# Graph attention with masked column softmax, residual add and layer norm

A Trainium2 kernel in raw Bass, and a series of changes to it. Each change is traced through the code, then its result is given.

The kernel runs eight batches of sixteen steps, with a prologue of nine steps at `b = -1`, and works ahead of each step by `CAST`, `TURN`, `RECT`, `SCORE` and `SPLIT` tiles. SP loads adjacency chunks, `x` tiles and residual rows; Pool casts adjacency into `mask`, adds `si` into `score` and adds rows; PE transposes, projects and accumulates into four `main` banks. ScalarE forms the rectified scores, exponentials and high halves of the fp16 splits, and VectorE forms row maxima, low halves, running sums in `acc` and layer-norm statistics. Buffers such as `adj_sb`, `mask`, `score` and `xstat` rotate over two or four slots. In the steps, order between engines comes from counting semaphores through `wait(eng, s, b, per_batch, count)`, which awaits `b * per_batch + count` and emits nothing where that is a constant of zero or less.

## The reference

~~~python
import numpy as np
import jax
import jax.numpy as jnp
def _softmax(x, axis=-1):
    return jax.nn.softmax(x, axis=axis)
def _gelu(x):
    return jax.nn.gelu(x, approximate=True)
def _silu(x):
    return jax.nn.silu(x)
def _sigmoid(x):
    return jax.nn.sigmoid(x)
def _layernorm(x, axis=-1, eps=1e-5):
    m = jnp.mean(x, axis=axis, keepdims=True)
    v = jnp.var(x, axis=axis, keepdims=True)
    return (x - m) / jnp.sqrt(v + eps)
def _scatter_add(tgt, idx, src, axis=0):
    return tgt.at[idx].add(src)
def _segment_sum(src, seg, n):
    return jax.ops.segment_sum(src, seg, n)
kernel_name = 'mk_adj_resnorm_d1_adj_512_8ec49c'
def setup_inputs(seed: int = 0):
    np.random.seed(seed)
    _w = jnp.asarray
    def _rec_inputs():
        import jax
        import jax.numpy as jnp
        _gk = jax.random.key(seed)
        x = -0.0002928 + 1 * jax.random.normal(jax.random.fold_in(_gk, 1), (8, 2048, 512), jnp.float32)
        _a = jax.random.bernoulli(jax.random.fold_in(_gk, 2), 0.00390625, (8, 2048, 2048))
        adj = _a.astype(jnp.int32)
        return x, adj
    x, adj = _rec_inputs()
    def _L0_gnn_setup():
        import jax, jax.numpy as jnp
        import numpy as np
        ALPHA = 0.2
        def _leaky(x):
            return jnp.where(x >= 0, x, ALPHA * x)
        key = jax.random.key(seed)
        k1, k2, k3, k4 = jax.random.split(key, 4)
        B, N, F_in, F_out = (4, 2048, 512, 512)
        h = jax.random.normal(k1, (B, N, F_in), dtype=jnp.float32)
        W = jax.random.normal(k2, (F_in, F_out), dtype=jnp.float32) * 0.05
        a = jax.random.normal(k3, (2 * F_out, 1), dtype=jnp.float32) * 0.05
        adj = jax.random.randint(k4, (B, N, N), 0, 2, dtype=jnp.int32)
        return {'h': h, 'W': W, 'a': a, 'adj': adj}
    _L0_gnn_all = _L0_gnn_setup()
    _L0_gnn_in = {k: v for k, v in _L0_gnn_all.items() if k in ('W', 'a', )}
    del _L0_gnn_all
    return {
        "x": x,
        "adj": adj,
        "L0_gnn_W": _L0_gnn_in["W"],
        "L0_gnn_a": _L0_gnn_in["a"],
    }
def reference(x, adj, L0_gnn_W, L0_gnn_a):
    import jax
    import jax.numpy as jnp
    def _L0_gnn_ref(h, W, a, adj):
        import jax, jax.numpy as jnp
        import numpy as np
        ALPHA = 0.2
        def _leaky(x):
            return jnp.where(x >= 0, x, ALPHA * x)
        F_out = W.shape[1]
        Wh = jnp.matmul(h, W)
        Wh_sg = jax.lax.stop_gradient(Wh)
        a1 = a[:F_out, 0]
        a2 = a[F_out:, 0]
        s_i = Wh_sg @ a1
        s_j = Wh_sg @ a2
        e = _leaky(s_i[:, :, None] + s_j[:, None, :])
        e = jnp.where(adj > 0, e, jnp.float32(-9000000000000000.0))
        attention = jax.nn.softmax(e, axis=1)
        h_prime = jnp.einsum('bij,bjf->bif', attention, Wh)
        return _leaky(h_prime)
    x = _layernorm(x + _L0_gnn_ref(x, L0_gnn_W, L0_gnn_a, adj), axis=-1)
    return x
_drawn_inputs = setup_inputs
def setup_inputs(seed=0):
    import zlib
    import numpy as np
    out = dict(_drawn_inputs(seed))
    spreads = {}
    factors = {}
    for name, (base, spread) in spreads.items():
        noise = np.random.default_rng([zlib.crc32(name.encode()), seed]).standard_normal(out[name].shape)
        drawn = base * np.exp(spread * noise) if base else spread * noise
        out[name] = jnp.asarray(drawn.astype(out[name].dtype))
    for name, factor in factors.items():
        out[name] = (out[name] * factor).astype(out[name].dtype)
    return out
~~~

## The kernel

This version passes the check below.

~~~python
import concourse.bass as bass
from concourse import mybir
from contextlib import ExitStack
def graph_attention_resnorm(nc, x, adj, w, a, out):
    f32, f16, bf16, i32 = mybir.dt.float32, mybir.dt.float16, mybir.dt.bfloat16, mybir.dt.int32
    ALU, ACT, AX = mybir.AluOpType, mybir.ActivationFunctionType, mybir.AxisListType
    P = 128
    B, N, D = x.shape
    KT = D // P
    STEPS = N // P
    GT = 4
    GROUPS = STEPS // GT
    IT = STEPS // GT
    PAIR = 2
    CHUNKS = 4
    CR = STEPS // CHUNKS
    CS = CHUNKS // PAIR
    XS = 2
    RING = 4
    ALPHA = 0.2
    EPS = 1e-5
    RISE = 1 / ALPHA - 1
    MASKED = -float(2 ** 53)
    SHIFT = 10.0
    TOP = float(2 ** 14)
    TINY = 1e-30
    CAST, TURN, RECT, SCORE, SPLIT = 8, 6, 6, 5, 4
    x_rows = x.rearrange("b (t p) d -> b t p d", p=P)
    out_rows = out.rearrange("b (t p) d -> b p t d", p=P)
    adj_rows = adj.rearrange("b (t p) j -> b p t j", p=P)
    w_rows = w.rearrange("(t p) f -> p t f", p=P)
    a_rows = a.rearrange("(s f) o -> s (f o)", s=2)
    ctx = ExitStack()
    with ctx:
        def sb(name, shape, dt=f32):
            return ctx.enter_context(nc.sbuf_tensor(name, shape, dt))
        def pb(name, shape, dt=f32):
            return ctx.enter_context(nc.psum_tensor(name, shape, dt))
        def sem(name):
            return ctx.enter_context(nc.semaphore(name))
        adj_sb = sb("adj_sb", [P, RING, CR, PAIR * P], i32)
        mask = sb("mask", [P, 2, STEPS, PAIR * P], bf16)
        score = sb("score", [P, 2, N])
        prob_hi = sb("prob_hi", [P, 2 * GT, N], f16)
        prob_lo = sb("prob_lo", [P, 2 * GT, N], f16)
        val_hi = sb("val_hi", [P, 2 * GT, D], f16)
        val_lo = sb("val_lo", [P, 2 * GT, D], f16)
        acc = sb("acc", [P, STEPS, D])
        x_sb = sb("x_sb", [P, 2, D])
        xstat = sb("xstat", [P, 2, D])
        xres = sb("xres", [P, 2, D])
        hrect = sb("hrect", [P, 2, D])
        xt_hi = sb("xt_hi", [P, 2, KT * P], f16)
        xt_lo = sb("xt_lo", [P, 2, KT * P], f16)
        w_hi = sb("w_hi", [P, KT, D], f16)
        w_lo = sb("w_lo", [P, KT, D], f16)
        wa = sb("wa", [P, 2, D])
        si = sb("si", [P, N])
        si_next = sb("si_next", [P, N])
        diag = sb("diag", [P, GT, P])
        ident = sb("ident", [P, P])
        ident_b = sb("ident_b", [P, P], bf16)
        ones = sb("ones", [P, P])
        junk_d = sb("junk_d", [P, 2, D], bf16)
        junk_a = sb("junk_a", [P, 2, D], bf16)
        s1 = sb("s1", [P, STEPS])
        s2_next = sb("s2_next", [P, STEPS])
        s2 = sb("s2", [P, STEPS])
        l1 = sb("l1", [P, STEPS])
        small = sb("small", [P, 16])
        l1max, xmax, xinv, xscale_next, unscale_next = (small[:, c:c + 1] for c in range(5))
        xscale, unscale_cur, unscale_neg, unscale_pos = (small[:, c:c + 1] for c in range(5, 9))
        wmax, wtop, winv, wscale, wunit = (small[:, c:c + 1] for c in range(9, 14))
        peak = sb("peak", [P, 2])
        negm = sb("negm", [P, 2])
        colsum = sb("colsum", [P, 2])
        inv = sb("inv", [P, 2])
        wacol = sb("wacol", [P, 2 * KT])
        bn = sb("bn", [P, IT, 6])
        mv = sb("mv", [P, IT, 2])
        vareps = sb("vareps", [P, IT])
        rstd = sb("rstd", [P, IT])
        half = sb("half", [P, IT])
        w_sb = acc[:, 0:KT, :]
        w_scaled = acc[:, KT:2 * KT, :]
        a_sb = acc[:, 2 * KT:2 * KT + 2, :]
        turned = pb("turned", [P, N], bf16)
        proj = pb("proj", [P, D])
        aux = pb("aux", [P, D])
        main = [pb(f"main{k}", [P, D]) for k in range(IT)]
        start_in = sem("start_in")
        adj_in = [sem(f"adj_in{k}") for k in range(RING)]
        x_in = [sem(f"x_in{k}") for k in range(2)]
        xstat_in = [sem(f"xstat_in{k}") for k in range(2)]
        xres_in = [sem(f"xres_in{k}") for k in range(2)]
        stored = [sem(f"stored{k}") for k in range(GT)]
        const_made = sem("const_made")
        setup_vec = sem("setup_vec")
        wa_part = sem("wa_part")
        setup_act = sem("setup_act")
        setup_pe = sem("setup_pe")
        cast_done = sem("cast_done")
        turn_done = sem("turn_done")
        score_done = sem("score_done")
        rect_done = sem("rect_done")
        leaky_done = sem("leaky_done")
        negm_done = sem("negm_done")
        exp_done = sem("exp_done")
        phi_done = sem("phi_done")
        plo_done = sem("plo_done")
        inv_done = sem("inv_done")
        xt_done = sem("xt_done")
        xhi_done = sem("xhi_done")
        xlo_done = sem("xlo_done")
        proj_done = sem("proj_done")
        vhi_done = sem("vhi_done")
        vlo_done = sem("vlo_done")
        main_done = sem("main_done")
        freed_act = sem("freed_act")
        freed_vec = sem("freed_vec")
        hrect_done = sem("hrect_done")
        hscaled_done = sem("hscaled_done")
        hleaky_done = sem("hleaky_done")
        resid_done = sem("resid_done")
        bn_part = sem("bn_part")
        bn_done = sem("bn_done")
        rstd_part = sem("rstd_part")
        rstd_done = sem("rstd_done")
        norm_done = sem("norm_done")
        sums_vec = sem("sums_vec")
        sums_act = sem("sums_act")
        diag_done = sem("diag_done")
        spread_done = sem("spread_done")
        spread_read = sem("spread_read")
        scale_part = sem("scale_part")
        scale_done = sem("scale_done")
        switched = sem("switched")
        unscale_done = sem("unscale_done")
        passed = sem("passed")
        block = ctx.enter_context(nc.Block())
        def wait(eng, s, b, per_batch, count):
            v = b * per_batch + count
            if not isinstance(v, int) or v > 0:
                eng.wait_ge(s, v)
        def part(eng):
            eng.sem_inc(passed, 1)
        def real(b, l, ahead):
            return not isinstance(b, int) or 0 <= STEPS * b + l + ahead < STEPS * B
        def run(eng, step):
            for l in range(STEPS - CAST - 1, STEPS):
                step(-1, l)
            with eng.Fori(0, B - 1) as b:
                for l in range(STEPS):
                    step(b, l)
            for l in range(STEPS):
                step(B - 1, l)
        def place(b, l):
            return b + l // STEPS, l % STEPS
        @block.sync
        def _(sp):
            sp.dma_start(w_sb, w_rows).then_inc(start_in, 16)
            sp.dma_start(a_sb, a_rows.rearrange("s (o f) -> o s f", o=1).to_broadcast([P, 2, D])).then_inc(start_in, 16)
            def load_stat(b, t):
                wait(sp, sums_vec, b, 2 * STEPS, 2 * (t - 1))
                part(sp)
                wait(sp, sums_act, b, STEPS, t - 1)
                part(sp)
                sp.dma_start(xstat[:, t % 2, :], x_rows[b, t, :, :]).then_inc(xstat_in[t % 2], 16)
            def step(b, l):
                if b != B - 1 if isinstance(b, int) else True:
                    if not isinstance(b, int) and l < STEPS // XS or (isinstance(b, int) and b >= 0 and l < STEPS // XS):
                        for t in range(XS * l, XS * l + XS):
                            load_stat(b + 1, t)
                if real(b, l, CAST + 1):
                    pb_, pt = place(b, l + CAST + 1)
                    for c in range(CS):
                        k = CS * pt + c
                        r, ck = pt // PAIR, CS * (pt % PAIR) + c
                        wait(sp, cast_done, pb_, CS * STEPS, k - RING + 1)
                        part(sp)
                        sp.dma_start(
                            adj_sb[:, k % RING, :, :],
                            adj_rows[pb_, :, CR * ck:CR * ck + CR, r * PAIR * P:(r + 1) * PAIR * P],
                        ).then_inc(adj_in[k % RING], 16)
                if real(b, l, TURN):
                    pb_, pt = place(b, l + TURN)
                    wait(sp, xt_done, pb_, STEPS, pt - 1)
                    part(sp)
                    sp.dma_start(x_sb[:, pt % 2, :], x_rows[pb_, pt, :, :]).then_inc(x_in[pt % 2], 16)
                if isinstance(b, int) and b < 0:
                    return
                if l >= STEPS - GT:
                    t = l - (STEPS - GT)
                    for it in range(IT * t, IT * t + IT):
                        wait(sp, resid_done, b, STEPS, max(it - 1, 0))
                        part(sp)
                        sp.dma_start(xres[:, it % 2, :], x_rows[b, it, :, :]).then_inc(xres_in[it % 2], 16)
                    if t:
                        store(b, t - 1)
                    if t == GT - 1:
                        store(b, t)
            def store(b, t):
                wait(sp, norm_done, b, STEPS, IT * t + IT)
                part(sp)
                sp.dma_start(out_rows[b, :, IT * t:IT * t + IT, :], acc[:, IT * t:IT * t + IT, :]).then_inc(stored[t], 16)
            for t in range(STEPS):
                load_stat(0, t)
            run(sp, step)
            for t in range(GT):
                sp.wait_ge(stored[t], 16 * B)
        @block.gpsimd
        def _(pool):
            nc.gpsimd.memset(ident[:, :], 0.0).then_inc(const_made, 1)
            nc.gpsimd.memset(ones[:, :], 1.0).then_inc(const_made, 1)
            nc.gpsimd.memset(half[:, :], -0.5).then_inc(const_made, 1)
            pool.wait_ge(const_made, 3)
            nc.gpsimd.affine_select(out=ident[:, :], in_=ident[:, :], compare_op=ALU.not_equal, fill=1.0,
                                    base=0, pattern=[[-1, P]], channel_multiplier=1).then_inc(const_made, 1)
            pool.wait_ge(const_made, 4)
            nc.gpsimd.tensor_copy(ident_b[:, :], ident[:, :]).then_inc(const_made, 1)
            def step(b, l):
                if real(b, l, CAST):
                    pb_, pt = place(b, l + CAST)
                    r = pt // PAIR
                    wait(pool, turn_done, pb_, STEPS, PAIR * (r - 1))
                    for c in range(CS):
                        k = CS * pt + c
                        ck = CS * (pt % PAIR) + c
                        wait(pool, adj_in[k % RING], pb_, 16 * CS * STEPS // RING, 16 * (k // RING + 1))
                        part(pool)
                        nc.gpsimd.tensor_scalar(mask[:, r % 2, CR * ck:CR * ck + CR, :], adj_sb[:, k % RING, :, :],
                                                0.0, MASKED, ALU.is_le, ALU.mult).then_inc(cast_done, 1)
                if real(b, l, RECT):
                    pb_, pt = place(b, l + RECT)
                    wait(pool, rect_done, pb_, STEPS, pt + 1)
                    nc.gpsimd.tensor_tensor(score[:, pt % 2, :], score[:, pt % 2, :], si[:, :], ALU.add).then_inc(leaky_done, 1)
                if isinstance(b, int) and b < 0:
                    return
                if l >= STEPS - GT:
                    t = l - (STEPS - GT)
                    if t:
                        deviations(b, t - 1)
                    for it in range(IT * t, IT * t + IT):
                        wait(pool, hscaled_done, b, STEPS, it + 1)
                        nc.gpsimd.tensor_tensor(acc[:, it, :], acc[:, it, :], hrect[:, it % 2, :], ALU.add).then_inc(hleaky_done, 1)
                        wait(pool, hleaky_done, b, STEPS, it + 1)
                        wait(pool, xres_in[it % 2], b, 16 * STEPS // 2, 16 * (it // 2 + 1))
                        nc.gpsimd.tensor_tensor(acc[:, it, :], acc[:, it, :], xres[:, it % 2, :], ALU.add).then_inc(resid_done, 1)
                    if t == GT - 1:
                        deviations(b, t)
            def deviations(b, t):
                wait(pool, bn_done, b, GT, t + 1)
                part(pool)
                nc.gpsimd.tensor_scalar(vareps[:, :], mv[:, :, 1], EPS, None, ALU.add).then_inc(rstd_part, 1)
                wait(pool, rstd_part, b, GT, t + 1)
                wait(pool, norm_done, b, STEPS, IT * t)
                nc.gpsimd.tensor_tensor(rstd[:, :], vareps[:, :], half[:, :], ALU.pow).then_inc(rstd_done, 1)
            run(pool, step)
        @block.scalar
        def _(act):
            act.wait_ge(setup_vec, 7)
            nc.scalar.activation(w_scaled, w_sb, ACT.Copy, scale=wscale).then_inc(setup_act, 1)
            act.wait_ge(setup_act, 1)
            nc.scalar.activation(w_hi[:, :, :], w_scaled, ACT.Copy).then_inc(setup_act, 1)
            for s in range(2):
                act.wait_ge(setup_pe, 2 + s)
                nc.scalar.activation(wa[:, s, :], aux[:, :], ACT.Copy).then_inc(setup_act, 1)
            def sum_tile(b, t):
                wait(act, xstat_in[t % 2], b, 16 * STEPS // 2, 16 * (t // 2 + 1))
                wait(act, sums_act, b, STEPS, t - 1)
                nc.scalar.activation(junk_a[:, t % 2, :], xstat[:, t % 2, :], ACT.Abs, accum_out=l1[:, t:t + 1]).then_inc(sums_act, 1)
            def diagonals(b, k):
                wait(act, sums_vec, b, 2 * STEPS, 2 * (GT * k + GT))
                for t in range(GT):
                    last = nc.scalar.activation(diag[:, t, :], ident[:, :], ACT.Copy, scale=s1[:, GT * k + t:GT * k + t + 1])
                last.then_inc(diag_done, 1)
            def take_spread(b, k):
                wait(act, spread_done, b, GROUPS + 1, k + 1)
                nc.scalar.activation(si_next[:, GT * P * k:GT * P * (k + 1)], aux[:, :], ACT.Copy).then_inc(spread_read, 1)
            def diagonal_of_max(b):
                wait(act, scale_part, b, 4, 1)
                nc.scalar.activation(diag[:, 0, :], ident[:, :], ACT.Copy, scale=l1max).then_inc(diag_done, 1)
            def rectify(b, l):
                pb_, pt = place(b, l + RECT)
                wait(act, plo_done, pb_, STEPS, pt - 1)
                wait(act, switched, pb_, 1, 1)
                nc.scalar.activation(score[:, pt % 2, :], si[:, :], ACT.Relu, bias=s2[:, pt:pt + 1],
                                     scale=RISE).then_inc(rect_done, 1)
            def exponential(b, l):
                pb_, pt = place(b, l + SCORE)
                q = pt % 2
                wait(act, score_done, pb_, STEPS, pt + 1)
                nc.scalar.activation(negm[:, q:q + 1], peak[:, q:q + 1], ACT.Copy, scale=-1.0, bias=SHIFT).then_inc(negm_done, 1)
                wait(act, negm_done, pb_, STEPS, pt + 1)
                wait(act, inv_done, pb_, STEPS, pt - 1)
                nc.scalar.activation(score[:, q, :], score[:, q, :], ACT.Exp, bias=negm[:, q:q + 1],
                                     accum_out=colsum[:, q:q + 1]).then_inc(exp_done, 1)
            def split_prob(b, l):
                pb_, pt = place(b, l + SPLIT)
                wait(act, exp_done, pb_, STEPS, pt + 1)
                wait(act, main_done, pb_, IT * STEPS, IT * GT * (pt // GT - 1))
                nc.scalar.activation(prob_hi[:, pt % (2 * GT), :], score[:, pt % 2, :], ACT.Copy).then_inc(phi_done, 1)
            def split_value(b, l):
                pb_, pt = place(b, l + SPLIT)
                wait(act, inv_done, pb_, STEPS, pt + 1)
                wait(act, proj_done, pb_, STEPS, pt + 1)
                nc.scalar.activation(val_hi[:, pt % (2 * GT), :], proj[:, :], ACT.Copy,
                                     scale=inv[:, pt % 2:pt % 2 + 1]).then_inc(vhi_done, 1)
            def split_x(b, l):
                pb_, pt = place(b, l + SCORE)
                wait(act, xt_done, pb_, STEPS, pt + 1)
                wait(act, proj_done, pb_, STEPS, pt - 1)
                nc.scalar.activation(xt_hi[:, pt % 2, :], aux[:, :], ACT.Copy, scale=xscale).then_inc(xhi_done, 1)
            def keep_first(b, it):
                wait(act, main_done, b, IT * STEPS, it + 1)
                wait(act, stored[it // IT], b, 16, 0)
                nc.scalar.activation(acc[:, it, :], main[it % IT][:, :], ACT.Copy).then_inc(freed_act, 1)
            def scale_rows(b, it):
                wait(act, freed_vec, b, (GROUPS - 1) * STEPS, IT + (GROUPS - 2) * STEPS + it + 1)
                wait(act, hleaky_done, b, STEPS, max(it - 1, 0))
                if it == 0:
                    wait(act, unscale_done, b, 1, 1)
                nc.scalar.activation(hrect[:, it % 2, :], acc[:, it, :], ACT.Relu, scale=unscale_pos).then_inc(hrect_done, 1)
                wait(act, hrect_done, b, STEPS, it + 1)
                nc.scalar.activation(acc[:, it, :], acc[:, it, :], ACT.Copy, scale=unscale_neg).then_inc(hscaled_done, 1)
            def step(b, l):
                before = isinstance(b, int) and b < 0
                follows = not isinstance(b, int) or 0 <= b < B - 1
                g, t = l // GT, l % GT
                def rows(k):
                    if before:
                        return
                    if g == 0:
                        keep_first(b, IT * t + k)
                    if g == GROUPS - 1:
                        scale_rows(b, IT * t + k)
                if real(b, l, SPLIT):
                    split_prob(b, l)
                rows(0)
                if real(b, l, SPLIT):
                    split_value(b, l)
                if real(b, l, SCORE):
                    exponential(b, l)
                rows(1)
                if follows and l < STEPS // XS:
                    for q in range(XS * l, XS * l + XS):
                        sum_tile(b + 1, q)
                if follows and l % 2 == 0 and 2 <= l <= 2 * GROUPS:
                    take_spread(b + 1, l // 2 - 1)
                if real(b, l, SCORE):
                    split_x(b, l)
                if real(b, l, RECT):
                    rectify(b, l)
                rows(2)
                if follows and l % 2 == 1 and l < 2 * GROUPS:
                    diagonals(b + 1, l // 2)
                if follows and l == 2 * GROUPS:
                    diagonal_of_max(b + 1)
                rows(3)
            for t in range(STEPS):
                sum_tile(0, t)
            for k in range(GROUPS):
                diagonals(0, k)
                take_spread(0, k)
            diagonal_of_max(0)
            run(act, step)
        @block.tensor
        def _(pe):
            def spread(n):
                return nc.tensor.matmul(aux[:, 0:n], ones[:, :], diag[:, 0:n // P, :], start=True, stop=True)
            pe.wait_ge(const_made, 5)
            pe.wait_ge(setup_vec, 2)
            spread(P).then_inc(setup_pe, 1)
            for s in range(2):
                pe.wait_ge(setup_vec, 8 + s)
                if s:
                    pe.wait_ge(setup_act, 2 + s)
                spread(KT * P).then_inc(setup_pe, 1)
            pe.wait_ge(setup_act, 4)
            def spread_sums(b, k):
                wait(pe, diag_done, b, GROUPS + 1, k + 1)
                spread(P if k == GROUPS else GT * P).then_inc(spread_done, 1)
            def turn_mask(b, l):
                pb_, pt = place(b, l + TURN)
                wait(pe, cast_done, pb_, CS * STEPS, CHUNKS * (pt // PAIR + 1))
                wait(pe, score_done, pb_, STEPS, pt)
                c = (pt % PAIR) * P
                for i in range(STEPS):
                    last = nc.tensor.transpose(turned[:, i * P:(i + 1) * P], mask[:, (pt // PAIR) % 2, i, c:c + P], ident_b[:, :])
                last.then_inc(turn_done, 1)
            def turn_x(b, l):
                pb_, pt = place(b, l + SCORE)
                wait(pe, x_in[pt % 2], pb_, 16 * STEPS // 2, 16 * (pt // 2 + 1))
                wait(pe, xlo_done, pb_, STEPS, pt)
                for k in range(KT):
                    last = nc.tensor.transpose(aux[:, k * P:(k + 1) * P], x_sb[:, pt % 2, k * P:(k + 1) * P], ident[:, :])
                last.then_inc(xt_done, 1)
            def project(b, l):
                pb_, pt = place(b, l + SPLIT)
                wait(pe, xlo_done, pb_, STEPS, pt + 1)
                wait(pe, vlo_done, pb_, STEPS, pt)
                terms = [(xt_hi, w_hi), (xt_hi, w_lo), (xt_lo, w_hi)]
                for k in range(KT):
                    for n, (l_, r_) in enumerate(terms):
                        last = nc.tensor.matmul(proj[:, :], l_[:, pt % 2, k * P:(k + 1) * P], r_[:, k, :],
                                                start=(k == 0 and n == 0), stop=(k == KT - 1 and n == 2))
                last.then_inc(proj_done, 1)
            def rows(b, l, k):
                g, t = l // GT, l % GT
                it = IT * t + k
                first = 2 * GT * 0 + GT * (g % 2)
                if g == 0 and t == 0:
                    wait(pe, freed_vec, b, (GROUPS - 1) * STEPS, k + 1)
                elif g == 0 or (g == 1 and t == 0):
                    wait(pe, freed_act, b, STEPS, IT * l + k - IT + 1)
                else:
                    wait(pe, freed_vec, b, (GROUPS - 1) * STEPS, IT + IT * l + k - IT + 1 - STEPS)
                for j in range(GT):
                    if it == 0:
                        wait(pe, plo_done, b, STEPS, GT * g + j + 1)
                        wait(pe, vlo_done, b, STEPS, GT * g + j + 1)
                    ph = prob_hi[:, first + j, it * P:(it + 1) * P]
                    pl = prob_lo[:, first + j, it * P:(it + 1) * P]
                    nc.tensor.matmul(main[k][:, :], ph, val_hi[:, first + j, :], start=(j == 0), stop=False)
                    nc.tensor.matmul(main[k][:, :], ph, val_lo[:, first + j, :], start=False, stop=False)
                    last = nc.tensor.matmul(main[k][:, :], pl, val_hi[:, first + j, :], start=False, stop=(j == GT - 1))
                last.then_inc(main_done, 1)
            def step(b, l):
                before = isinstance(b, int) and b < 0
                follows = not isinstance(b, int) or 0 <= b < B - 1
                if real(b, l, SPLIT):
                    project(b, l)
                if follows and l % 2 == 0 and 2 <= l <= 2 * GROUPS:
                    spread_sums(b + 1, l // 2 - 1)
                if not before:
                    rows(b, l, 0)
                if follows and l == 2 * GROUPS + 1:
                    spread_sums(b + 1, GROUPS)
                if real(b, l, TURN):
                    turn_mask(b, l)
                if not before:
                    rows(b, l, 1)
                if follows and l % 2 == 0 and 2 <= l <= 2 * GROUPS:
                    wait(pe, spread_read, b + 1, GROUPS + 1, l // 2)
                if follows and l == 2 * GROUPS + 1:
                    wait(pe, spread_read, b + 1, GROUPS + 1, GROUPS + 1)
                if real(b, l, SCORE):
                    turn_x(b, l)
                if not before:
                    rows(b, l, 2)
                    rows(b, l, 3)
            for k in range(GROUPS + 1):
                spread_sums(0, k)
                wait(pe, spread_read, 0, GROUPS + 1, k + 1)
            run(pe, step)
        @block.vector
        def _(dve):
            dve.sem_inc(freed_vec, IT)
            dve.wait_ge(start_in, 32)
            nc.vector.tensor_reduce(wmax, w_sb, AX.XY, ALU.max, apply_absolute_value=True).then_inc(setup_vec, 1)
            dve.wait_ge(const_made, 5)
            dve.wait_ge(setup_vec, 1)
            nc.vector.tensor_scalar(diag[:, 0, :], ident[:, :], wmax, None, ALU.mult).then_inc(setup_vec, 1)
            dve.wait_ge(setup_pe, 1)
            nc.vector.reduce_max(wtop, aux[:, 0:P], AX.X).then_inc(setup_vec, 1)
            dve.wait_ge(setup_vec, 3)
            nc.vector.tensor_scalar(wtop, wtop, TINY, None, ALU.max).then_inc(setup_vec, 1)
            dve.wait_ge(setup_vec, 4)
            nc.vector.tensor_scalar(wunit, wtop, 1.0 / TOP ** 2, None, ALU.mult).then_inc(setup_vec, 1)
            nc.vector.reciprocal(winv, wtop).then_inc(setup_vec, 1)
            dve.wait_ge(setup_vec, 6)
            nc.vector.tensor_scalar(wscale, winv, TOP, None, ALU.mult).then_inc(setup_vec, 1)
            for s in range(2):
                for k in range(KT):
                    wait(dve, wa_part, 0, 0, s * KT + k - 1)
                    nc.vector.tensor_tensor_reduce(
                        out=junk_d[:, k % 2, :], in0=w_sb[:, k, :], in1=a_sb[:, s, :], scale=1.0, scalar=0.0,
                        op0=ALU.mult, op1=ALU.add, accum_out=wacol[:, s * KT + k:s * KT + k + 1]).then_inc(wa_part, 1)
            dve.wait_ge(wa_part, 2 * KT)
            for s in range(2):
                if s:
                    dve.wait_ge(setup_pe, 2)
                for k in range(KT):
                    last = nc.vector.tensor_scalar(diag[:, k, :], ident[:, :], wacol[:, s * KT + k:s * KT + k + 1],
                                                   None, ALU.mult)
                last.then_inc(setup_vec, 1)
            dve.wait_ge(setup_act, 2)
            nc.vector.tensor_tensor(w_lo[:, :, :], w_scaled, w_hi[:, :, :], ALU.subtract).then_inc(setup_vec, 1)
            dve.wait_ge(setup_vec, 10)
            dve.wait_ge(setup_act, 4)
            def sum_tile(b, t):
                wait(dve, xstat_in[t % 2], b, 16 * STEPS // 2, 16 * (t // 2 + 1))
                for side, sums in enumerate((s1, s2_next)):
                    wait(dve, sums_vec, b, 2 * STEPS, 2 * t + side - 1 if t else 0)
                    nc.vector.tensor_tensor_reduce(
                        out=junk_d[:, side, :], in0=xstat[:, t % 2, :], in1=wa[:, side, :], scale=1.0, scalar=0.0,
                        op0=ALU.mult, op1=ALU.add, accum_out=sums[:, t:t + 1]).then_inc(sums_vec, 1)
            def largest_sum(b):
                wait(dve, sums_act, b, STEPS, STEPS)
                nc.vector.reduce_max(l1max, l1[:, :], AX.X).then_inc(scale_part, 1)
            def scales(b):
                wait(dve, spread_done, b, GROUPS + 1, GROUPS + 1)
                nc.vector.reduce_max(xmax, aux[:, 0:P], AX.X).then_inc(spread_read, 1)
                wait(dve, spread_read, b, GROUPS + 1, GROUPS + 1)
                nc.vector.tensor_scalar(xmax, xmax, TINY, None, ALU.max).then_inc(scale_part, 1)
                wait(dve, scale_part, b, 4, 2)
                nc.vector.reciprocal(xinv, xmax).then_inc(scale_part, 1)
                nc.vector.tensor_scalar(unscale_next, xmax, wunit, None, ALU.mult).then_inc(scale_part, 1)
                wait(dve, scale_part, b, 4, 4)
                nc.vector.tensor_scalar(xscale_next, xinv, TOP, None, ALU.mult).then_inc(scale_done, 1)
            def take_unscale(b):
                wait(dve, hscaled_done, b, STEPS, 0)
                nc.vector.tensor_scalar(unscale_neg, unscale_cur, ALPHA, None, ALU.mult)
                nc.vector.tensor_scalar(unscale_pos, unscale_cur, 1 - ALPHA, None, ALU.mult).then_inc(unscale_done, 1)
            def switch(b):
                wait(dve, leaky_done, b, STEPS, 0)
                wait(dve, xhi_done, b, STEPS, 0)
                wait(dve, xlo_done, b, STEPS, 0)
                wait(dve, unscale_done, b, 1, 0)
                wait(dve, scale_done, b, 1, 1)
                wait(dve, spread_read, b, GROUPS + 1, GROUPS + 1)
                nc.vector.tensor_copy(si[:, :], si_next[:, :])
                nc.vector.tensor_scalar(s2[:, :], s2_next[:, :], RISE, None, ALU.mult)
                nc.vector.tensor_copy(unscale_cur, unscale_next)
                nc.vector.tensor_copy(xscale, xscale_next).then_inc(switched, 1)
                wait(dve, switched, b, 1, 1)
            def mask_score(b, l):
                pb_, pt = place(b, l + SCORE)
                q = pt % 2
                wait(dve, turn_done, pb_, STEPS, pt + 1)
                wait(dve, leaky_done, pb_, STEPS, pt + 1)
                part(dve)
                nc.vector.tensor_tensor_reduce(
                    out=score[:, q, :], in0=turned[:, :], in1=score[:, q, :], scale=ALPHA, scalar=-3.0e38,
                    op0=ALU.add, op1=ALU.max, accum_out=peak[:, q:q + 1]).then_inc(score_done, 1)
            def low_prob(b, l):
                pb_, pt = place(b, l + SPLIT)
                wait(dve, phi_done, pb_, STEPS, pt + 1)
                nc.vector.tensor_tensor(prob_lo[:, pt % (2 * GT), :], score[:, pt % 2, :], prob_hi[:, pt % (2 * GT), :],
                                        ALU.subtract).then_inc(plo_done, 1)
            def invert(b, l):
                pb_, pt = place(b, l + SPLIT)
                wait(dve, exp_done, pb_, STEPS, pt + 1)
                wait(dve, vlo_done, pb_, STEPS, pt - 1)
                nc.vector.reciprocal(inv[:, pt % 2:pt % 2 + 1], colsum[:, pt % 2:pt % 2 + 1]).then_inc(inv_done, 1)
            def low_value(b, l):
                pb_, pt = place(b, l + SPLIT)
                wait(dve, vhi_done, pb_, STEPS, pt + 1)
                nc.vector.scalar_tensor_tensor(
                    out=val_lo[:, pt % (2 * GT), :], in0=proj[:, :], scalar=inv[:, pt % 2:pt % 2 + 1],
                    in1=val_hi[:, pt % (2 * GT), :], op0=ALU.mult, op1=ALU.subtract).then_inc(vlo_done, 1)
            def low_x(b, l):
                pb_, pt = place(b, l + SCORE)
                wait(dve, xhi_done, pb_, STEPS, pt + 1)
                nc.vector.scalar_tensor_tensor(
                    out=xt_lo[:, pt % 2, :], in0=aux[:, :], scalar=xscale, in1=xt_hi[:, pt % 2, :],
                    op0=ALU.mult, op1=ALU.subtract).then_inc(xlo_done, 1)
            def add_rows(b, l, k):
                g, t = l // GT, l % GT
                it = IT * t + k
                wait(dve, main_done, b, IT * STEPS, IT * l + k + 1)
                if g == 1:
                    wait(dve, freed_act, b, STEPS, it + 1)
                else:
                    wait(dve, freed_vec, b, (GROUPS - 1) * STEPS, IT + (g - 2) * STEPS + it + 1)
                nc.vector.tensor_tensor(acc[:, it, :], main[k][:, :], acc[:, it, :], ALU.add).then_inc(freed_vec, 1)
            def moments(b, t):
                for k in range(IT):
                    wait(dve, resid_done, b, STEPS, IT * t + k + 1)
                    wait(dve, bn_done, b, GT, t)
                    nc.vector.bn_stats(bn[:, k, :], acc[:, IT * t + k, :]).then_inc(bn_part, 1)
                wait(dve, bn_part, b, STEPS, IT * t + IT)
                wait(dve, rstd_part, b, GT, t)
                part(dve)
                for k in range(IT):
                    last = nc.vector.bn_aggr(mv[:, k, :], bn[:, k, :])
                last.then_inc(bn_done, 1)
            def normalise(b, t):
                wait(dve, rstd_done, b, GT, t + 1)
                for k in range(IT):
                    it = IT * t + k
                    nc.vector.tensor_scalar(acc[:, it, :], acc[:, it, :], mv[:, k, 0:1], rstd[:, k:k + 1],
                                            ALU.subtract, ALU.mult).then_inc(norm_done, 1)
            def step(b, l):
                before = isinstance(b, int) and b < 0
                follows = not isinstance(b, int) or 0 <= b < B - 1
                g, t = l // GT, l % GT
                def rows(k):
                    if not before and g > 0:
                        add_rows(b, l, k)
                if real(b, l, SCORE):
                    mask_score(b, l)
                rows(0)
                if real(b, l, SPLIT):
                    invert(b, l)
                    low_prob(b, l)
                    low_value(b, l)
                rows(1)
                if follows and l < STEPS // XS:
                    for q in range(XS * l, XS * l + XS):
                        sum_tile(b + 1, q)
                    if l == STEPS // XS - 1:
                        largest_sum(b + 1)
                if follows and l == 2 * GROUPS + 1:
                    scales(b + 1)
                if real(b, l, SCORE):
                    low_x(b, l)
                if l == STEPS - RECT and not before:
                    take_unscale(b)
                if l == STEPS - RECT and real(b, l, RECT):
                    switch(b + 1)
                rows(2)
                last_group = not before and g == GROUPS - 1
                if last_group and t:
                    moments(b, t - 1)
                rows(3)
                if last_group and t:
                    normalise(b, t - 1)
                if last_group and t == GT - 1:
                    moments(b, t)
                    normalise(b, t)
            for t in range(STEPS):
                sum_tile(0, t)
            largest_sum(0)
            scales(0)
            run(dve, step)
_INS = ["x", "adj", "L0_gnn_W", "L0_gnn_a"]
def kernel(**inputs):
    import numpy as np
    import concourse.bacc as bacc
    from concourse.bass_utils import run_bass_kernel_spmd
    nc = bacc.Bacc("TRN2", target_bir_lowering=False, num_devices=1,
                   dynamic_dma_scratch_size=1024)
    arrays, args = {}, []
    for name in _INS:
        v = np.ascontiguousarray(inputs[name])
        arrays[f"in_{name}"] = v
        args.append(nc.dram_tensor(f"in_{name}", v.shape, mybir.dt.from_np(v.dtype), kind="ExternalInput").ap())
    shape = inputs["x"].shape
    args.append(nc.dram_tensor("out_y", shape, mybir.dt.float32, kind="ExternalOutput").ap())
    graph_attention_resnorm(nc, *args)
    r = run_bass_kernel_spmd(nc, [arrays], core_ids=[0])
    return r.results[0]["out_y"]
~~~

## The check

Each version is built for the chip and then run in the instruction-level simulator with its race detector on. The run must end, and the outputs must be finite and agree with the reference within bounds. A version can fail by a data race (a PSUM bank conflict among them), a semaphore race, a deadlock, NaN or inf, wrong values, a read of memory that it has not written, or a refusal by the build. The simulator fills memory that was never written with NaN and refuses most reads of bytes that still belong to an earlier tile.

## Change 1, to the kernel above

~~~diff
--- before.py
+++ after.py
@@ -138,8 +138,13 @@
         unscale_done = sem("unscale_done")
         passed = sem("passed")
         block = ctx.enter_context(nc.Block())
+        LEAD = {s.name: 1 for s in (hleaky_done, main_done, bn_done, hscaled_done, rstd_part, norm_done, resid_done)}
+        LEAD.update({s.name: 16 for s in stored})
+        def lead(eng, *sems):
+            for s in sems:
+                eng.sem_inc(s, LEAD[s.name])
         def wait(eng, s, b, per_batch, count):
-            v = b * per_batch + count
+            v = b * per_batch + count + (LEAD.get(s.name, 0) if per_batch else 0)
             if not isinstance(v, int) or v > 0:
                 eng.wait_ge(s, v)
         def part(eng):
@@ -207,9 +212,10 @@
                 load_stat(0, t)
             run(sp, step)
             for t in range(GT):
-                sp.wait_ge(stored[t], 16 * B)
+                sp.wait_ge(stored[t], 16 * B + LEAD[stored[t].name])
         @block.gpsimd
         def _(pool):
+            lead(pool, hleaky_done, rstd_part, resid_done)
             nc.gpsimd.memset(ident[:, :], 0.0).then_inc(const_made, 1)
             nc.gpsimd.memset(ones[:, :], 1.0).then_inc(const_made, 1)
             nc.gpsimd.memset(half[:, :], -0.5).then_inc(const_made, 1)
@@ -258,6 +264,7 @@
             run(pool, step)
         @block.scalar
         def _(act):
+            lead(act, hscaled_done)
             act.wait_ge(setup_vec, 7)
             nc.scalar.activation(w_scaled, w_sb, ACT.Copy, scale=wscale).then_inc(setup_act, 1)
             act.wait_ge(setup_act, 1)
@@ -368,6 +375,7 @@
         def _(pe):
             def spread(n):
                 return nc.tensor.matmul(aux[:, 0:n], ones[:, :], diag[:, 0:n // P, :], start=True, stop=True)
+            lead(pe, main_done)
             pe.wait_ge(const_made, 5)
             pe.wait_ge(setup_vec, 2)
             spread(P).then_inc(setup_pe, 1)
@@ -456,6 +464,7 @@
         @block.vector
         def _(dve):
             dve.sem_inc(freed_vec, IT)
+            lead(dve, bn_done, norm_done)
             dve.wait_ge(start_in, 32)
             nc.vector.tensor_reduce(wmax, w_sb, AX.XY, ALU.max, apply_absolute_value=True).then_inc(setup_vec, 1)
             dve.wait_ge(const_made, 5)
@@ -549,6 +558,14 @@
                 nc.vector.scalar_tensor_tensor(
                     out=val_lo[:, pt % (2 * GT), :], in0=proj[:, :], scalar=inv[:, pt % 2:pt % 2 + 1],
                     in1=val_hi[:, pt % (2 * GT), :], op0=ALU.mult, op1=ALU.subtract).then_inc(vlo_done, 1)
+            def cast_mask(b, l, c):
+                if real(b, l, CAST):
+                    pb_, pt = place(b, l + CAST)
+                    r, k, ck = pt // PAIR, CS * pt + c, CS * (pt % PAIR) + c
+                    wait(dve, turn_done, pb_, STEPS, PAIR * (r - 1))
+                    wait(dve, adj_in[k % RING], pb_, 16 * CS * STEPS // RING, 16 * (k // RING + 1))
+                    nc.vector.tensor_scalar(mask[:, r % 2, CR * ck:CR * ck + CR, :], adj_sb[:, k % RING, :, :],
+                                            0.0, MASKED, ALU.is_le, ALU.mult).then_inc(cast_done, 1)
             def low_x(b, l):
                 pb_, pt = place(b, l + SCORE)
                 wait(dve, xhi_done, pb_, STEPS, pt + 1)
@@ -595,6 +612,7 @@
                     invert(b, l)
                     low_prob(b, l)
                     low_value(b, l)
+                cast_mask(b, l, 0)
                 rows(1)
                 if follows and l < STEPS // XS:
                     for q in range(XS * l, XS * l + XS):
@@ -614,6 +632,7 @@
                 if last_group and t:
                     moments(b, t - 1)
                 rows(3)
+                cast_mask(b, l, 1)
                 if last_group and t:
                     normalise(b, t - 1)
                 if last_group and t == GT - 1:
~~~

The change adds a `LEAD` offset to waits on eight kinds of semaphore, issues leading increments from four engines, and adds `cast_mask` calls to the VectorE step beside Pool's cast. Two things are to be checked: whether every semaphore in `LEAD`, `stored` included, receives the lead its waits expect, and whether the writers of `mask` raise `cast_done` by the count its waiters assume.

`LEAD` gives each `stored` semaphore 16, and the `lead` calls name `hleaky_done`, `rstd_part`, `resid_done`, `hscaled_done`, `main_done`, `bn_done` and `norm_done`. No line leads `stored`. At `b = 0`, `keep_first` therefore awaits 16 that only `store` can raise, while `store` awaits `norm_done` for rows that `keep_first` must start. That circle lies in step 0 of batch 0, after the prologue.

In prologue step `l = 8`, Pool and VectorE both cast chunk `k = 0` from `adj_sb` slot 0, each raising `cast_done`. SP reloads slot 0 with `k = 4` after `wait(sp, cast_done, pb_, CS * STEPS, k - RING + 1)`, which is 1. Pool's cast alone supplies it, while VectorE still has sums and `scales(0)` ahead of its step 8.

VectorE's cast awaits only `adj_in[0]` at 16, the first load. The second load, which takes the count to 32, is unordered against that read, so it is a data race on `adj_sb` before the missing lead is reached. The doubled count also lets PE's wait of 4 pass with half of a pair cast.

Verdict: it fails with a data race.

Result: the version failed with a data race.

~~~text
RaceCondition: Single-core race (core 0)
READ(adj_sb) without proper synchronization with prior op WRITE(adj_sb) that updates adj_in0 to 32, but this READ only waited on adj_in0 >= 16. The prior op is SDMA packets on HWDGE queue of SP (qSPDynamicHW) engines 0,1,2,3,4,5,6,7,8,9,10,11,12,13,14,15 (#22 on engine 0).
Prior Instruction I-140 :  SP DMACopy out=[dt.int32@adj_sb_set:[[4096, 128], [256, 4], [1, 256]]] in=[dt.int32@in_adj_set+256:[[2048, 128], [262144, 4], [1, 256]]] queue=qSPDynamicHW mode=Copy oob_is_err=True cce_op=AluOpType.bypass single_packet=False ant_dge_precooked=True  update:S[adj_in0]+=16
[cut]
~~~

## Change 2, to the kernel above

~~~diff
--- before.py
+++ after.py
@@ -138,8 +138,13 @@
         unscale_done = sem("unscale_done")
         passed = sem("passed")
         block = ctx.enter_context(nc.Block())
+        LEAD = {s.name: 1 for s in (hleaky_done, main_done, bn_done, hscaled_done, rstd_part, norm_done, resid_done)}
+        LEAD.update({s.name: 16 for s in stored})
+        def lead(eng, *sems):
+            for s in sems:
+                eng.sem_inc(s, LEAD[s.name])
         def wait(eng, s, b, per_batch, count):
-            v = b * per_batch + count
+            v = b * per_batch + count + (LEAD.get(s.name, 0) if per_batch else 0)
             if not isinstance(v, int) or v > 0:
                 eng.wait_ge(s, v)
         def part(eng):
@@ -158,6 +163,7 @@
             return b + l // STEPS, l % STEPS
         @block.sync
         def _(sp):
+            lead(sp, *stored)
             sp.dma_start(w_sb, w_rows).then_inc(start_in, 16)
             sp.dma_start(a_sb, a_rows.rearrange("s (o f) -> o s f", o=1).to_broadcast([P, 2, D])).then_inc(start_in, 16)
             def load_stat(b, t):
@@ -207,9 +213,10 @@
                 load_stat(0, t)
             run(sp, step)
             for t in range(GT):
-                sp.wait_ge(stored[t], 16 * B)
+                sp.wait_ge(stored[t], 16 * B + LEAD[stored[t].name])
         @block.gpsimd
         def _(pool):
+            lead(pool, hleaky_done, rstd_part, resid_done)
             nc.gpsimd.memset(ident[:, :], 0.0).then_inc(const_made, 1)
             nc.gpsimd.memset(ones[:, :], 1.0).then_inc(const_made, 1)
             nc.gpsimd.memset(half[:, :], -0.5).then_inc(const_made, 1)
@@ -258,6 +265,7 @@
             run(pool, step)
         @block.scalar
         def _(act):
+            lead(act, hscaled_done)
             act.wait_ge(setup_vec, 7)
             nc.scalar.activation(w_scaled, w_sb, ACT.Copy, scale=wscale).then_inc(setup_act, 1)
             act.wait_ge(setup_act, 1)
@@ -368,6 +376,7 @@
         def _(pe):
             def spread(n):
                 return nc.tensor.matmul(aux[:, 0:n], ones[:, :], diag[:, 0:n // P, :], start=True, stop=True)
+            lead(pe, main_done)
             pe.wait_ge(const_made, 5)
             pe.wait_ge(setup_vec, 2)
             spread(P).then_inc(setup_pe, 1)
@@ -456,6 +465,7 @@
         @block.vector
         def _(dve):
             dve.sem_inc(freed_vec, IT)
+            lead(dve, bn_done, norm_done)
             dve.wait_ge(start_in, 32)
             nc.vector.tensor_reduce(wmax, w_sb, AX.XY, ALU.max, apply_absolute_value=True).then_inc(setup_vec, 1)
             dve.wait_ge(const_made, 5)
~~~

The change gives the semaphores in `LEAD` a leading increment at the start of an engine's stream and adds the same offset inside `wait` and to the final waits on `stored`. Two things are to be checked: whether each semaphore in `LEAD` receives its lead exactly once, and whether every wait on one of them, first-batch waits with small counts included, still stands for the same completed work.

`LEAD` holds eleven names. Pool leads `hleaky_done`, `rstd_part` and `resid_done`; ScalarE `hscaled_done`; PE `main_done`; VectorE `bn_done` and `norm_done`; SP the four `stored`, by 16 each. Every `lead` call stands at the head of its stream, outside `run` and ahead of any wait on that engine. Each name gets its lead once, and nothing can hold it back.

Every wait on these names goes through `wait` with a nonzero `per_batch`, except the last loop of SP, which now awaits 16 * 8 + 16 = 144. Both sides grow by the same amount, so each wait stands for the same completed work: the last `add_rows` of batch 0 awaits `main_done` at 65, the lead plus 64 rows.

In the loop `b` is not an `int`, so the guard `v > 0` emits the same waits as before, and those whose count was 0 now await the lead. In batch 0 `keep_first` awaits 16, and `take_unscale`, the first `moments` and the first `deviations` await 1; the leads alone meet these. `split_prob` computes -16 + 1 for tiles 0 to 3 and still emits nothing; for tiles 4 to 7 it awaits 1, which PE's lead supplies.

Verdict: it passes the check.

Result: the version passed the check.

## Change 3, on top of change 2

~~~diff
--- before.py
+++ after.py
@@ -226,17 +226,6 @@
             pool.wait_ge(const_made, 4)
             nc.gpsimd.tensor_copy(ident_b[:, :], ident[:, :]).then_inc(const_made, 1)
             def step(b, l):
-                if real(b, l, CAST):
-                    pb_, pt = place(b, l + CAST)
-                    r = pt // PAIR
-                    wait(pool, turn_done, pb_, STEPS, PAIR * (r - 1))
-                    for c in range(CS):
-                        k = CS * pt + c
-                        ck = CS * (pt % PAIR) + c
-                        wait(pool, adj_in[k % RING], pb_, 16 * CS * STEPS // RING, 16 * (k // RING + 1))
-                        part(pool)
-                        nc.gpsimd.tensor_scalar(mask[:, r % 2, CR * ck:CR * ck + CR, :], adj_sb[:, k % RING, :, :],
-                                                0.0, MASKED, ALU.is_le, ALU.mult).then_inc(cast_done, 1)
                 if real(b, l, RECT):
                     pb_, pt = place(b, l + RECT)
                     wait(pool, rect_done, pb_, STEPS, pt + 1)
@@ -559,6 +548,14 @@
                 nc.vector.scalar_tensor_tensor(
                     out=val_lo[:, pt % (2 * GT), :], in0=proj[:, :], scalar=inv[:, pt % 2:pt % 2 + 1],
                     in1=val_hi[:, pt % (2 * GT), :], op0=ALU.mult, op1=ALU.subtract).then_inc(vlo_done, 1)
+            def cast_mask(b, l, c):
+                if real(b, l, CAST):
+                    pb_, pt = place(b, l + CAST)
+                    r, k, ck = pt // PAIR, CS * pt + c, CS * (pt % PAIR) + c
+                    wait(dve, turn_done, pb_, STEPS, PAIR * (r - 1))
+                    wait(dve, adj_in[k % RING], pb_, 16 * CS * STEPS // RING, 16 * (k // RING + 1))
+                    nc.vector.tensor_scalar(mask[:, r % 2, CR * ck:CR * ck + CR, :], adj_sb[:, k % RING, :, :],
+                                            0.0, MASKED, ALU.is_le, ALU.mult).then_inc(cast_done, 1)
             def low_x(b, l):
                 pb_, pt = place(b, l + SCORE)
                 wait(dve, xhi_done, pb_, STEPS, pt + 1)
@@ -605,6 +602,7 @@
                     invert(b, l)
                     low_prob(b, l)
                     low_value(b, l)
+                cast_mask(b, l, 0)
                 rows(1)
                 if follows and l < STEPS // XS:
                     for q in range(XS * l, XS * l + XS):
@@ -624,6 +622,7 @@
                 if last_group and t:
                     moments(b, t - 1)
                 rows(3)
+                cast_mask(b, l, 1)
                 if last_group and t:
                     normalise(b, t - 1)
                 if last_group and t == GT - 1:
~~~

The change removes the mask cast from Pool's step and issues it on VectorE through `cast_mask`, one half after `low_value` and the other after `rows(3)`. Two things are to be checked: whether VectorE's waits on `turn_done` and `adj_in` can always be met by work that does not wait on later VectorE instructions, and whether `mask` and `adj_sb` slots are rewritten only after their last readers finish.

Count tiles through the batches. In step `l` VectorE casts tile `l + 8`, awaiting `turn_done` at `PAIR * (r - 1)`, no more than `l + 6`. `mask_score` in the same step has already awaited `l + 6`; prologue steps before `mask_score` starts compute zero or less. The chunks are `k = 2l + 16` and `2l + 17`. SP loads them in step `l - 1`, awaiting `cast_done` at `k - 3`, no more than `2l + 14`, the casts through step `l - 2`. Ahead of that load, SP's `load_stat` and `store` await sums and `normalise` of VectorE's step `l - 2`. PE's `turn_mask` of step `l` needs no more than `2l + 16` casts, all in VectorE's steps through `l - 1`. Every wait points backwards.

For slots, the Trainium skill's page "PSUM — Partial Sum Buffer" makes VectorE strict FIFO and matmul completion in program order. VectorE is now the only caster, two per tile and 32 per batch, so `cast_done` at `k + 1` means chunk `k` was read before load `k + 4` replaces it. A `mask` slot is rewritten for pair `r` after `turn_done` covers pair `r - 2`, raised by each tile's last transpose.

Verdict: it passes the check.

Result: the version passed the check.
